# A change to a kernel

A Trainium2 kernel in raw Bass. Each change is traced through the code before it is run; then its result is given, and at the end why.

## The inputs

The reference program's inputs, by name, type and shape:

~~~text
x: float32 [16, 112, 256]
cond_1024: float32 [16, 256]
ctx_1024: float32 [16, 375, 256]
L0_xcond_attn1_wq: float32 [256, 1024]
L0_xcond_attn1_wk: float32 [256, 1024]
L0_xcond_attn1_wv: float32 [256, 1024]
L0_xcond_attn1_wo: float32 [1024, 256]
L0_xcond_attn1_bo: float32 [256]
L0_xcond_attn2_wq: float32 [256, 1024]
L0_xcond_attn2_wk: float32 [256, 1024]
L0_xcond_attn2_wv: float32 [256, 1024]
L0_xcond_attn2_wo: float32 [1024, 256]
L0_xcond_attn2_bo: float32 [256]
L0_xcond_ff_w1: float32 [256, 2048]
L0_xcond_ff_b1: float32 [2048]
L0_xcond_ff_w2: float32 [1024, 256]
L0_xcond_ff_b2: float32 [256]
L0_xcond_norm1_w: float32 [256, 512]
L0_xcond_norm1_b: float32 [512]
L0_xcond_norm2_w: float32 [256, 512]
L0_xcond_norm2_b: float32 [512]
L0_xcond_norm3_w: float32 [256, 512]
L0_xcond_norm3_b: float32 [512]
L0_ffn_router_w: float32 [256, 64]
L0_ffn_shared_gate_w: float32 [256, 128]
L0_ffn_shared_up_w: float32 [256, 128]
L0_ffn_shared_down_w: float32 [128, 256]
L0_ffn_expert_gate_k: float32 [64, 256, 128]
L0_ffn_expert_up_k: float32 [64, 256, 128]
L0_ffn_expert_down_k: float32 [64, 128, 256]
L1_xcond_ln1_w: float32 [256]
L1_xcond_ln1_b: float32 [256]
L1_xcond_ln2_w: float32 [256]
L1_xcond_ln2_b: float32 [256]
L1_xcond_Wq: float32 [1024, 256]
L1_xcond_Wkv: float32 [2048, 256]
L1_xcond_Wo: float32 [256, 1024]
L1_ffn_W1: float32 [8, 256, 1024]
L1_ffn_b1: float32 [8, 1024]
L1_ffn_W2: float32 [8, 1024, 256]
L1_ffn_b2: float32 [8, 256]
L1_ffn_Wr: float32 [256, 8]
L1_ffn_br: float32 [8]
~~~

## The kernel

This version passes the check below. Parts that the changes do not touch are left out, as marked.

~~~python
from contextlib import ExitStack
import concourse.bass as bass
from concourse import mybir
F32 = mybir.dt.float32
I32 = mybir.dt.int32
ALU = mybir.AluOpType
ACT = mybir.ActivationFunctionType
AXX = mybir.AxisListType.X
PE, DVE = mybir.EngineType.PE, mybir.EngineType.DVE
B, T, D = 16, 112, 256
S = 375
H, DH = 16, 64
INNER = H * DH
P = 128
DC = D // P
IC = INNER // P
SC = 125
NS = S // SC
KV = S + T
KC = 122
NK = 4
DFF = 1024
FC = DFF // P
EPS = 1e-5
QSCALE = 1.0 / 8.0
TOK = B * T
RSQRT_SEED = float(0x5F3759DF)
class Tally:
# ... lines 29 to 40 left out
    def enter(self, i, per):
        self.off += self.k
        if self.k:
            self.start, self.k = self.base + self.k, 0
        elif self.start is None:
            self.start = self.base
        self.per = per
        self.base = self.start + i * per
    def leave(self, turns):
        assert self.k == self.per, (self.k, self.per)
        self.base, self.k, self.off = self.start + turns * self.per, 0, self.off + self.k
        self.start = None
class Experts:
    def __init__(self, n, experts, topk, ring, wsize):
        self.n, self.E, self.K, self.R, self.wsize = n, experts, topk, ring, wsize
# ... lines 56 to 61 left out
        self.m2 = i % 2
        self.j = unroll * turn + i
def build(nc, a, out, stop=None):
    with ExitStack() as ctx:
        def sb(name, shape, dt=F32):
            return ctx.enter_context(nc.sbuf_tensor(name, shape, dt))
        def ps(name, shape):
            return ctx.enter_context(nc.psum_tensor(name, shape, F32))
        def sem(name):
            return ctx.enter_context(nc.semaphore(name))
        X = sb("X", [T, B, D])
        W = sb("W", [P, 22528])
        ident = sb("ident", [P, P])
        condT = sb("condT", [P, DC, B])
        cols = sb("cols", [P, 100])
# ... lines 77 to 83 left out
        v1 = sb("v1", [P, 1, INNER])
        qT2 = qT1
        kT2 = sb("kT2", [P, IC, KV])
        v2 = sb("v2", [SC, NK, INNER])
        ctxT = sb("ctxT", [P, DC, KV])
# ... lines 89 to 101 left out
        spreadL = norms[:].rearrange("t i (h d) -> t (i h) d", h=4)
        ctxr, ctxn = (v[0:SC].rearrange("p c n -> p (c n)")[:, 0:NS * D].rearrange("p (c d) -> p c d", c=NS)
                      for v in (kT1, v1))
        latn = R2
        affL = sb("affL", [P, 4, B])
        cst, cmv = sb("cst", [P, 4, 6]), sb("cmv", [P, 4, 2])
        cve, crt, cry = sb("cve", [P, 4]), sb("crt", [P, 4]), sb("cry", [P, 4])
        st, mv = sb("st", [P, B, 6]), sb("mv", [P, B, 2])
        ve, rt, ry = sb("ve", [P, B]), sb("rt", [P, B]), sb("ry", [P, B])
        L0E, L1E = Experts(0, 64, 8, 8, 768), Experts(1, 8, 1, 4, 5376)
        L1RUN = TOK // P + L1E.E - 1
        ones = sb("ones", [P, P])
        before = sb("before", [P, P])
# ... lines 115 to 150 left out
        ids = sb("ids", [P, L0E.NBLK], I32)
        idc = sb("idc", [P, 4], I32)
        st8 = sb("st8", [T, 2, 8], I32)
# ... lines 154 to 159 stand in the diff
        ysb = flat[:, 2304:3328].rearrange("p (u d) -> p u d", u=4)
        shw = W[:, 14336:15104]
# ... lines 162 to 166 left out
        psG = ps("psG", [P, 4, 512])
        psT = ps("psT", [P, 2, 512])
        psO = ps("psO", [P, 2, 512])
# ... lines 170 to 174 left out
        wqL, wkvL, woL = wview(0, 2, 1024), wview(2048, 2, 2048), wview(6144, 8, 256)
        NB, FB = 0, 12
        LN1W, LN1B, LN2W, LN2B = 28, 30, 32, 34
# ... lines 178 to 185 left out
        act_full, act_evac = sem("act_full"), sem("act_evac")
        dve_full, dve_evac = sem("dve_full"), sem("dve_evac")
# ... lines 188 to 192 left out
        dve_step, pool_step = sem("dve_step"), sem("pool_step")
# ... lines 194 to 196 left out
        wL_in, ctxr_in = sem("wL_in"), sem("ctxr_in")
        ctx_stats, lat_stats, lat_ready = sem("ctx_stats"), sem("lat_stats"), sem("lat_ready")
        x3_done = sem("x3_done")
        sh_in = sem("sh_in")
        def wait_apart(eng, s, value):
            value = value if isinstance(value, int) else eng.snap(eng.to_reg(value))
            eng.wait_ge(consts, 1)
            eng.wait_ge(s, value)
        def inverse_root(engine, chain, y, var, t, v):
            chain(engine.tensor_scalar(v, var, EPS, None, ALU.add))
            chain(engine.tensor_scalar(y.bitcast(I32), v.bitcast(I32), -0.5, RSQRT_SEED, ALU.mult, ALU.add))
            for _ in range(3):
                chain(engine.tensor_tensor(t, y, y, ALU.mult))
                chain(engine.tensor_tensor(t, t, v, ALU.mult))
                chain(engine.tensor_scalar(t, t, -0.5, 1.5, ALU.mult, ALU.add))
                chain(engine.tensor_tensor(y, y, t, ALU.mult))
        def inverse_root_column(engine, note, chain, y, var, t, v):
            for i in range(1, 3):
                note(engine.tensor_scalar(v[:, i:i + 1], var, EPS, 64.0 / 4 ** i, ALU.add, ALU.mult))
            chain(engine.tensor_scalar(v[:, 0:1], var, EPS, 64.0, ALU.add, ALU.mult))
            chain(engine.tensor_scalar(y.bitcast(I32), v[:, 0:1].bitcast(I32), -0.5, RSQRT_SEED - 2.0 ** 31, ALU.mult,
                                       ALU.add))
            for i in range(3):
                chain(engine.tensor_scalar(t, y, y, v[:, i:i + 1], ALU.mult, ALU.mult))
                chain(engine.tensor_scalar(y, t, -3.0, y, ALU.add, ALU.mult))
# ... lines 222 to 287 left out
        ACTL_JOBS, DVEL_JOBS = 10, 11
# ... lines 289 to 292 left out
        S0, S1 = Signals(0, L0E.R), Signals(1, L1E.R)
        hd = nc.dram_tensor("normed_rows", (TOK, D), F32, kind="Internal").ap()
# ... lines 295 to 304 left out
        def _(sp):
# ... lines 306 to 323 left out
            sp.dma_start(ctxT[:, :, 0:S], a["ctxT"][0].rearrange("(c p) s -> p c s", p=P)).then_inc(ctx_in, 16)
# ... lines 325 to 333 left out
            def store_rows(r):
                sp.wait_ge(S0.normed, r + 1)
                sp.dma_start(hd.rearrange("(b t) d -> b t d", t=T)[bass.ds(r, 1)].rearrange("o t d -> (o t) d"),
                             hrow[:]).then_inc(S0.h_stored, 16)
            def next_context(b):
                sp.wait_ge(dve_evac, JOBS_BEFORE + DVE_JOBS * b + V2_JOB)
                sp.dma_start(ctxT[:, :, 0:S],
                             a["ctxT"][bass.ds(b + 1, 1)].rearrange("o (c p) s -> p (o c) s", p=P)).then_inc(ctx_in, 16)
            next_context(0)
            with sp.Fori(1, B - 1) as b:
                store_rows(b - 1)
# ... lines 345 to 350 stand in the diff
                sp.wait_ge(s.tables, 1)
                def weights(turn, i, wait):
                    rank = l.R * turn + i
                    if wait:
                        last = sp.value_load(lrow[0:1, bass.ds(rank - l.R, 1)], min_val=0, max_val=l.NBLK)
                        sp.wait_ge(s.y_full, last + 1)
                    e = sp.value_load(rrow[0:1, bass.ds(rank, 1)], min_val=0, max_val=l.E - 1)
                    dst = W[:, RING + i * l.wsize:RING + (i + 1) * l.wsize]
                    sp.dma_start(dst, a["ew0"][bass.ds(e, 1)].rearrange("o p n -> (o p) n")).then_inc(s.ring_in[i], 16)
# ... lines 360 to 379 left out
            def experts1(l, s):
# ... lines 381 to 388 left out
                for e in range(4, l.E):
                    last = sp.value_load(lrow[0:1, e - 4:e - 3], min_val=0, max_val=l.NBLK)
                    sp.wait_ge(s.y_done, last + 1)
                    weights1(e)
                    if e > 4:
                        arrived1(e - 1)
                arrived1(l.E - 1)
# ... lines 396 to 402 stand in the diff
            weights1(1)
            def context_of(b):
                sp.wait_ge(lat_ready, b)
                sp.dma_start(ctxr[:], a["ctx"][bass.ds(b, 1)].rearrange("o (c p) d -> p (o c) d", p=SC)).then_inc(ctxr_in, 16)
            def store_rows1(r):
# ... lines 408 to 413 stand in the diff
                context_of(b)
                store_rows1(b - 3)
# ... lines 416 to 419 left out
            for g in range(0, B, 4):
                sp.wait_ge(S1.combined, g + 4)
                sp.dma_start(out[g:g + 4].rearrange("b t d -> t b d"), X[:, g:g + 4, :]).then_inc(out_done, 16)
            sp.wait_ge(out_done, 16 * B // 4)
        @block.gpsimd
        def _(pool):
            nc.gpsimd.memset(ident[:], 0.0).then_inc(consts, 1)
# ... lines 427 to 441 left out
            def chain(ins):
                ins.then_inc(pool_step, 1)
                wait_apart(pool, pool_step, step.next())
            def note(ins):
                ins.then_inc(pool_step, 1)
                step.next()
            def norm1(b):
                one = bass.ds(b, 1)
                xb = X[:, one, :].rearrange("t o d -> t (o d)")
                chain(nc.gpsimd.tensor_tensor(xs, xb, mu1[:, one].broadcast_to([T, D]), ALU.subtract))
                chain(nc.gpsimd.tensor_tensor(xn, xs, rs1[:, one].broadcast_to([T, D]), ALU.mult))
                nc.gpsimd.tensor_tensor(xnb, xn, rows[:, 0, :], ALU.add)
                nc.gpsimd.tensor_tensor(hn1, xn, rs2[:, one].broadcast_to([T, D]), ALU.mult).then_inc(hn1_ready, 1)
            pool.wait_ge(small_in, 96)
# ... lines 456 to 461 stand in the diff
                nc.gpsimd.tensor_copy(mur[:, bass.ds(r, 1)], mv[0:T, 1, 0:1])
                nc.gpsimd.tensor_copy(rsr[:, bass.ds(r, 1)], ry[0:T, 1:2])
                wait_apart(pool, S0.h_stored, 16 * r + 16)
                chain(nc.gpsimd.tensor_tensor(hrow[:], X[:, bass.ds(r, 1), :].rearrange("t o d -> t (o d)"),
                                              mv[0:T, 1, 0:1].broadcast_to([T, D]), ALU.subtract))
                nc.gpsimd.tensor_tensor(hrow[:], hrow[:], ry[0:T, 1:2].broadcast_to([T, D]), ALU.mult).then_inc(S0.normed, 1)
# ... lines 468 to 476 left out
            def batch(b, first, last):
                if not first:
                    normalise_tile(b - 1)
                wait_apart(pool, dve_evac, JOBS_BEFORE + DVE_JOBS * b + R1_JOB)
# ... lines 481 to 485 left out
                wait_apart(pool, dve_evac, JOBS_BEFORE + DVE_JOBS * b + R2_JOB - 2 * last)
# ... lines 487 to 489 left out
                if not first:
                    wait_apart(pool, S0.scat_a, 16 * L0E.K * b)
            pool.wait_ge(S0.table_filled, 16 * TABLE[0] // P)
            batch(0, True, False)
            with pool.Fori(1, B - 1) as b:
                step.enter(b - 1, 14)
                batch(b, False, False)
# ... lines 497 to 502 stand in the diff
            rows0 = table[0].rearrange("(n p) o -> n (p o)", p=P)
            for i, n in enumerate((P, L0E.NBLK - P)):
                nc.gpsimd.indirect_dma_start(
                    out=idrow[0:n, i, :], out_offset=None, in_=rows0,
                    in_offset=bass.IndirectOffsetOnAxis(ap=gcol[0:n, i:i + 1], axis=0)).then_inc(S0.idrow_in, 16)
            def gathers1(l, s):
                for j in range(L1RUN):
                    if j >= 4:
                        pool.wait_ge(s.xT_full, j - 3)
                    nc.gpsimd.indirect_dma_start(
                        out=xg[:, j % 4, :], out_offset=None, in_=hd,
                        in_offset=bass.IndirectOffsetOnAxis(ap=ids[:, j:j + 1], axis=0)).then_inc(s.xg_in[j % 4], 16)
            def gathers0(l, s):
                for j in range(l.NBLK):
# ... lines 517 to 523 stand in the diff
                pool.wait_ge(s.ids_in, 1)
                if l.n == 0:
# ... lines 526 to 529 left out
                for i in range(4):
                    pool.wait_ge(s.y_stored[i], 16 * len(range(i, run, 4)) + 16)
            def fetch0(b, reuse):
# ... lines 533 to 537 left out
                for k in range(L0E.K):
                    nc.gpsimd.indirect_dma_start(
                        out=yk[:, k, :], out_offset=None, in_=ydram[0],
                        in_offset=bass.IndirectOffsetOnAxis(ap=st8[:, 0, k:k + 1], axis=0)).then_inc(S0.yk_in[0], 16)
            def fetch1():
                pool.wait_ge(S1.slots_ok, B + 1)
                for b in range(B):
# ... lines 545 to 556 stand in the diff
                inverse_root_column(nc.gpsimd, note, chain, r1, var, rt[0:T, 0:1], ve[0:T, 0:3])
                chain(nc.gpsimd.tensor_tensor(left, var, r1, ALU.mult))
                chain(nc.gpsimd.tensor_tensor(left, left, r1, ALU.mult))
                xb = X[:, bass.ds(b, 1), :].rearrange("t o d -> t (o d)")
                nc.gpsimd.tensor_tensor(latn[:], xb, cmv[0:T, 3, 0:1].broadcast_to([T, D]), ALU.subtract)
                inverse_root_column(nc.gpsimd, note, chain, r2, left, rt[0:T, 0:1], ve[0:T, 0:3])
                chain(nc.gpsimd.tensor_tensor(ry[0:T, 2:3], r1, r2, ALU.mult))
                nc.gpsimd.tensor_tensor(latn[:], latn[:], ry[0:T, 2:3].broadcast_to([T, D]), ALU.mult).then_inc(lat_ready, 1)
            def normalise1(r, reuse=True):
# ... lines 566 to 571 left out
                nc.gpsimd.tensor_tensor(hrow[:], hrow[:], ry[0:T, 1:2].broadcast_to([T, D]), ALU.mult).then_inc(S1.normed, 1)
            def scatter1(r, reuse=True):
# ... lines 574 to 576 left out
                nc.gpsimd.tensor_copy(st8[:, 1, 0:1], sloti[:, bass.ds(r, 1), 1:2].rearrange("t o k -> t (o k)"))
                chain(nc.gpsimd.tensor_copy(stt[:, 1:2], tok[:, bass.ds(r, 1)]))
# ... lines 579 to 590 stand in the diff
                if routed:
                    scatter1(b - 3, routed > 1)
                context_rows(b + 1)
# ... lines 594 to 612 left out
        def _(pe):
            act, dve = Tally(), Tally()
            unit, outs, sums = Tally(), Tally(), Tally()
            ca, cd = Tally(), Tally()
            def bank_for_act():
                n = act.next()
                if not (isinstance(n, int) and n <= 2):
                    pe.wait_ge(act_evac, n - 2)
                return psG[:, act.turn, :]
            def bank_for_dve():
                n = dve.next()
                if not (isinstance(n, int) and n <= 2):
                    pe.wait_ge(dve_evac, n - 2)
                return psG[:, 2 + dve.turn, :]
            def evacuated():
                pe.wait_ge(act_evac, act.now())
                pe.wait_ge(dve_evac, dve.now())
# ... lines 630 to 674 left out
            def attention(qT, kT, v, keys, size, spread, banks={}, fill=None):
# ... lines 676 to 720 left out
            def project_T(wt, hT, n0, nchunks, bank):
                for j in range(nchunks):
                    for c in range(DC):
                        mm = nc.tensor.matmul(bank[:, j * T:(j + 1) * T], wt[:, c, n0 + j * P:n0 + (j + 1) * P],
                                              hT[:, c, :], start=(c == 0), stop=(c == DC - 1))
                return mm
            def keys_T(wt, n0, j, src, n, bank):
                for c in range(DC):
                    mm = nc.tensor.matmul(bank[:, 0:n], wt[:, c, n0 + j * P:n0 + (j + 1) * P], src[:, c, 0:n],
                                          start=(c == 0), stop=(c == DC - 1))
                return mm
# ... lines 732 to 783 left out
            first = True
# ... lines 785 to 792 left out
            first = False
# ... lines 794 to 968 left out
            def tables1():
# ... lines 970 to 984 left out
                nc.tensor.transpose(psO[:, 1, 0:NB_], idrowf[0:NB_, 0, :], ident[0:NB_, 0:NB_]).then_inc(S0.idT_full, 1)
# ... lines 986 to 992 left out
            def blocks0(l, s):
# ... lines 994 to 997 left out
                def weights(c, rank):
                    return W[:, bass.ds(RING + (rank % l.R) * l.wsize + 256 * c, 256)]
                def step(turn, i, lo, hi=0):
                    j = At(turn, i, UNROLL)
# ... lines 1002 to 1008 stand in the diff
                    if lo >= 1 and hi < 2:
                        rank = rank_at(i - 1, l)
# ... lines 1011 to 1017 stand in the diff
                    if lo >= 2 and hi < 3:
                        pe.wait_ge(s.h_done, j.j + 1)
                        nc.tensor.transpose(psT[:, j.m2, 0:P], hh[:, j.m2, :], ident[:]).then_inc(s.hT_full, 1)
                    j = At(turn, i - 3, UNROLL)
                    if lo >= 3:
                        pe.wait_ge(s.hT_done, j.j + 1)
                        if not (isinstance(j.j, int) and j.j < 2):
                            pe.wait_ge(s.y_done, j.j - 1)
# ... lines 1026 to 1036 left out
            def blocks1(l, s):
                pe.wait_ge(s.tables, 1)
                pe.sem_inc(s.y_full, 1)
                def step(turn, i, lo, hi=0):
# ... lines 1041 to 1054 left out
                    if lo >= 1 and hi < 2:
                        rank = rank_at((i - 1) % 4, l)
# ... lines 1057 to 1102 left out
            def transpose_kv(b):
                pe.wait_ge(lat_ready, b + 1)
                for c in range(DC):
                    bank = bank_for_act() if c == 0 else bank_for_dve()
                    for i in range(NS):
                        nc.tensor.transpose(bank[:, i * SC:(i + 1) * SC], ctxn[:, i, c * P:(c + 1) * P],
                                            ident[0:SC, 0:SC])
                    nc.tensor.transpose(bank[:, S:KV], latn[:, c * P:(c + 1) * P],
                                        ident[0:T, 0:T]).then_inc(act_full if c == 0 else dve_full, 1)
            def keysL():
                for j in range(IC):
                    if j % 2 == 0:
                        keys_T(wkvL, 0, j, ctxT, KV, bank_for_act()).then_inc(act_full, 1)
                    else:
                        keys_T(wkvL, 0, j, ctxT, KV, bank_for_dve()).then_inc(dve_full, 1)
            def valuesL(c):
                k0, kn = chunks(KV, KC)[c]
                values(wkvL, INNER, ctxT, k0, kn, 0, bank_for_act()).then_inc(act_full, 1)
                values(wkvL, INNER, ctxT, k0, kn, 1, bank_for_dve()).then_inc(dve_full, 1)
            def queriesL():
                lat = ctxT[:, :, S:KV]
                project_T(wqL, lat, 0, 4, bank_for_act()).then_inc(act_full, 1)
                project_T(wqL, lat, 512, 4, bank_for_dve()).then_inc(dve_full, 1)
            def rest_L(r=None):
                valuesL(1)
                queriesL()
                if r is not None:
                    tile_logits1(r)
                valuesL(2)
# ... lines 1132 to 1144 stand in the diff
                else:
                    banks = held(0, 0)
                if routed:
# ... lines 1148 to 1153 stand in the diff
                project_out(woL, oT, IC)
                if routed:
                    tile_T1(b - 1)
                if more:
# ... lines 1158 to 1184 left out
        def _(act):
            jobs, unit, scaled = Tally(), Tally(), Tally()
            def filled(alone=False):
                wait_apart(act, act_full, jobs.next())
                return psG[:, 0 if alone else jobs.turn, :]
# ... lines 1190 to 1198 left out
            def attention(keys, size):
                nb = len(chunks(keys, size))
                u0 = unit.now()
                def exp(s, i):
                    act.wait_ge(max_ready, u0 + 2 * s + i + 1)
                    h = 2 * s + i
                    nc.scalar.activation(probs[:, 2 * (s % 2) + i, 0:keys], psG[0:T, score_banks(s)[i], 0:keys], ACT.Exp,
                                         bias=nmax[:, h:h + 1], accum_out=rsum[:, h:h + 1]).then_inc(probs_ready, 1)
# ... lines 1207 to 1218 left out
            def copy4(dst, scale=None):
                bank = filled()
                kw = {"scale": scale} if scale else {}
                nc.scalar.activation(dst, bank[:, 0:4 * T].rearrange("p (j t) -> p j t", j=4), ACT.Copy,
                                     **kw).then_inc(act_evac, 1)
            def affine(hT, n, b):
                bank = filled()
                for c in range(DC):
                    e = nc.scalar.activation(hT[:, c, :], bank[:, c * T:(c + 1) * T], ACT.Identity,
                                             bias=aff[:, 4 * n + 2 + c, bass.ds(b, 1)],
                                             scale=aff[:, 4 * n + c, bass.ds(b, 1)])
# ... lines 1230 to 1249 left out
            def batch(b, begin, last):
# ... lines 1251 to 1277 left out
                for half in range(2):
                    bank = filled()
                    for j in range(4):
                        f = 4 * half + j
                        e = nc.scalar.activation(gel[:, f, :], bank[:, j * T:(j + 1) * T], ACT.Gelu,
                                                 bias=cols[:, FB + FC + f:FB + FC + f + 1])
                    e.then_inc(act_evac, 1)
# ... lines 1285 to 1294 left out
            def shared():
                s = S0
                for b in range(1, B + 2):
# ... lines 1298 to 1301 left out
                    if b - 2 >= 0:
                        act.wait_ge(s.sh_hT, b - 1)
                        nc.scalar.activation(hhT[:, b % 2, 0:T], psG[:, 3, 0:T], ACT.Copy).then_inc(s.sh_hTc, 1)
            def route(l, s):
                act.wait_ge(s.scores_ok, 1)
# ... lines 1307 to 1313 stand in the diff
                def step(turn, i, lo, hi=0):
                    j = At(turn, i - 1)
                    if lo >= 1 and hi < 2:
                        act.wait_ge(s.gu_full, j.j + 1)
                        nc.scalar.activation(sg[:, j.m2, :], psG[:, 2 + j.m2, 0:P], ACT.Silu).then_inc(s.sg_done, 1)
                    j = At(turn, i - 3)
# ... lines 1320 to 1326 stand in the diff
                    step(0, i, i)
                with act.Fori(1, l.NBLK // 4) as turn:
# ... lines 1329 to 1332 left out
            def blocks1(l, s):
                for i in range(4):
                    act.sem_inc(s.y_stored[i], 16)
                def step(turn, i, lo, hi=0):
                    j = At(turn, i - 2)
                    if lo >= 2:
                        act.wait_ge(s.hT_full, 2 * j.j + 1)
                        nc.scalar.activation(h1T[:, 0:512], psG[:, 2, :], ACT.Copy).then_inc(s.hT_done, 1)
# ... lines 1341 to 1350 left out
                    if lo >= 2:
                        act.wait_ge(s.y_full, j.j + 2)
                        act.wait_ge(s.y_stored[j.m], 16 * j.turn + 16)
                        act.wait_ge(s.y_done, j.j + 2)
# ... lines 1355 to 1364 left out
            def copy_kv(b):
                bank = filled()
                nc.scalar.activation(ctxT[:, 0, 0:S], bank[:, 0:S], ACT.Identity, bias=cols[:, LN1B:LN1B + 1],
                                     scale=cols[:, LN1W:LN1W + 1])
# ... lines 1369 to 1378 stand in the diff
                nc.scalar.activation(v2[0:kn, c, 0:512], bank[0:kn, :], ACT.Copy).then_inc(act_evac, 1)
            def values_queriesL():
                valuesL(0)
                valuesL(1)
# ... lines 1383 to 1406 stand in the diff
            blocks1(L1E, S1)
        @block.vector
        def _(dve):
            jobs, unit, step, halves, gels = Tally(), Tally(), Tally(), Tally(), Tally()
            def chain(ins):
                ins.then_inc(dve_step, 1)
                wait_apart(dve, dve_step, step.next())
            def note(ins):
                ins.then_inc(dve_step, 1)
                step.next()
            def filled(alone=False):
                dve.wait_ge(dve_full, jobs.next())
                return psG[:, 2 if alone else 2 + jobs.turn, :]
# ... lines 1420 to 1467 left out
            def scaled_outputs():
                for g in range(2):
                    done = halves.next()
# ... lines 1471 to 1491 left out
            def attention(keys, size, spread, between=None):
# ... lines 1493 to 1512 left out
            def copy4(dst, scale=None):
                bank = filled()
                src = bank[:, 0:4 * T].rearrange("p (j t) -> p j t", j=4)
                if scale:
                    nc.vector.tensor_scalar(dst, src, scale, None, ALU.mult).then_inc(dve_evac, 1)
                else:
                    nc.vector.tensor_copy(dst, src).then_inc(dve_evac, 1)
# ... lines 1520 to 1563 left out
            def slots(r, i):
# ... lines 1565 to 1579 left out
                if i == 10:
                    settled()
                    note(nc.vector.reciprocal(wsum[:], wsum[:]))
                if i == 12:
# ... lines 1584 to 1589 stand in the diff
                keys2(5, True)
                if not begin:
# ... lines 1592 to 1614 left out
                nc.vector.tensor_tensor(R1[:], bank[0:T, 0:D], xnb, ALU.add).then_inc(dve_evac, 1)
# ... lines 1616 to 1639 left out
                for half in range(2):
                    bank = filled()
                    dve.wait_ge(act_evac, gels.next())
# ... lines 1643 to 1646 left out
                    e.then_inc(dve_evac, 1)
# ... lines 1648 to 1651 left out
                nc.vector.tensor_tensor(X[:, bass.ds(b, 1), :].rearrange("t o d -> t (o d)"), bank[0:T, 0:D], R2b[:],
                                        ALU.add).then_inc(dve_evac, 1)
# ... lines 1654 to 1663 left out
            for t in (jobs, unit, step, halves):
                t.leave(B - 2)
            gels.base, gels.k = JOBS_BEFORE + ACT_JOBS * (B - 1) + 8, 0
# ... lines 1667 to 1672 stand in the diff
                chain(nc.vector.tensor_scalar(ecoli[0:E, :], ecoli[0:E, :], 7, None, ALU.arith_shift_right))
                chain(nc.vector.tensor_copy(ecol[0:E, 1:2], ecoli[0:E, :]))
# ... lines 1675 to 1709 left out
            def compact(b, i):
# ... lines 1711 to 1715 left out
                note(nc.vector.scalar_tensor_tensor(repr_[:], iotaf[0:T, 0:64], tofr[:, i:i + 1], shift[:],
                                                    ALU.is_equal, ALU.mult, accum_out=slofr[:, i:i + 1]))
# ... lines 1718 to 1731 stand in the diff
                for b in range(B):
                    nc.vector.tensor_scalar(hall[:, b, :], X[:, b, :], mur[:, b:b + 1], rsr[:, b:b + 1], ALU.subtract,
                                            ALU.mult).then_inc(s.sh_rows, 1)
                for b in range(B + 3):
# ... lines 1736 to 1747 left out
                    if b == IDS_AT - 1:
                        dve.wait_ge(s.idrow_in, 32)
                        nc.vector.tensor_copy(idrowf[:, 0, :], idrow[:, 0, :])
                        nc.vector.tensor_copy(idrowf[0:L0E.NBLK - P, 1, :], idrow[0:L0E.NBLK - P, 1, :]).then_inc(s.idrow_ok, 1)
                    if b == IDS_AT:
# ... lines 1753 to 1760 stand in the diff
                dve.wait_ge(s.sh_done, B)
            def tile_T1(r):
# ... lines 1763 to 1788 left out
            def tables1():
# ... lines 1790 to 1807 left out
                nc.vector.memset(rt[:, 4:5], 0.0).then_inc(s.scores_ok, 1)
# ... lines 1809 to 1816 left out
                nc.vector.tensor_copy(ids[:, 0:NB_], psO[:, 1, 0:NB_]).then_inc(s.ids_in, 1)
# ... lines 1818 to 1821 left out
            def blocks0(l, s):
                def step(turn, i, lo, hi=0):
# ... lines 1824 to 1830 stand in the diff
                        dve.wait_ge(s.hT_full, j.j + 1)
                        nc.vector.tensor_copy(hhT[:, j.m2, :], psT[:, j.m2, 0:P]).then_inc(s.hT_done, 1)
# ... lines 1833 to 1844 left out
            def blocks1(l, s):
                dve.sem_inc(s.y_done, 1)
                ranks = [dve.alloc_register(f"rank_of_rows{i}") for i in range(4)]
                def bias(i, at, n):
                    rank = dve.snap(ranks[i % 4], min_val=0, max_val=l.E - 1)
                    return W[:, bass.ds((rank + 2) % 4 * l.wsize + at, n)]
                def step(turn, i, lo, hi=0):
# ... lines 1852 to 1870 left out
                    if lo >= 2:
                        dve.wait_ge(s.y_full, j.j + 2)
                        dve.wait_ge(s.y_stored[j.m], 16 * j.turn + 16)
                        nc.vector.tensor_tensor(ysb[:, j.m, :], psO[:, j.m2, 0:D], bias(i - 2, 5120, 256),
                                                ALU.add).then_inc(s.y_done, 1)
# ... lines 1876 to 1883 left out
            def add_rows(b, k):
                if k == 0:
                    wait_apart(dve, S0.yk_in[0], 16 * L0E.K * (b + 1))
                else:
                    wait_apart(dve, dve_step, step.now())
                xb = X[:, bass.ds(b, 1), :].rearrange("t o d -> t (o d)")
                e = nc.vector.scalar_tensor_tensor(xb, yk[:, k, :],
                                                   wgt[:, bass.ds(b, 1), k:k + 1].rearrange("t o k -> t (o k)"),
                                                   xb, ALU.mult, ALU.add)
                if k < L0E.K - 1:
                    e.then_inc(dve_step, 1)
                    step.next()
                else:
                    e.then_inc(S0.combined, 1)
            def combine1():
                for b in range(B):
                    dve.wait_ge(S1.yk_in[b // 4], 64)
# ... lines 1901 to 1907 stand in the diff
                xb = X[:, bass.ds(b, 1), :].rearrange("t o d -> t (o d)")
                wait_apart(dve, S0.combined, b + 1)
                chain(nc.vector.bn_stats(cst[0:T, 3, :], xb))
                nc.vector.bn_aggr(cmv[0:T, 3, :], cst[0:T, 3, :]).then_inc(lat_stats, 1)
            def context_piece(b, s):
                if s in (4, 6, 8):
                    if s == 4:
                        dve.wait_ge(ctxr_in, 16 * b + 16)
                    c = (s - 4) // 2
                    note(nc.vector.bn_stats(cst[0:SC, c, :], ctxr[:, c, :]))
                if s == 10:
                    settled()
                    for c in range(NS):
                        e = nc.vector.bn_aggr(cmv[0:SC, c, :], cst[0:SC, c, :])
                    e.then_inc(ctx_stats, 1)
# ... lines 1923 to 1931 left out
            def copy_kv(b):
                bank = filled()
                nc.vector.tensor_scalar(ctxT[:, 1, 0:S], bank[:, 0:S], cols[:, LN1W + 1:LN1W + 2],
# ... lines 1935 to 1944 stand in the diff
                kn = chunks(KV, KC)[c][1]
                bank = filled()
                nc.vector.tensor_copy(v2[0:kn, c, 512:1024], bank[0:kn, :]).then_inc(dve_evac, 1)
            def rest_L(r=None):
                valuesL(1)
                copy4(qT2[:, 4:8, :], QSCALE)
                if r is not None:
                    choose1(r)
# ... lines 1953 to 1973 stand in the diff
                    valuesL(0)
                    if behind:
                        behind(4)
                bank = filled()
                xb = X[:, bass.ds(b, 1), :].rearrange("t o d -> t (o d)")
                nc.vector.tensor_tensor(xb, bank[0:T, 0:D], xb, ALU.add).then_inc(dve_evac, 1)
                wait_apart(dve, dve_evac, jobs.now())
# ... lines 1981 to 1984 left out
                nc.vector.bn_aggr(mv[0:T, 1, :], st[0:T, 1, :]).then_inc(S0.measured, 1)
# ... lines 1986 to 2055 left out
~~~

## The check

Each version is built for the chip and then run in the instruction-level simulator with its race detector on. The run must end, and the outputs must be finite and agree with the reference within bounds. A version can fail by a data race, a semaphore race, a deadlock, NaN or inf, wrong values, a read of memory that it has not written, or a refusal by the build. The simulator fills memory that was never written with NaN and refuses most reads of bytes that still belong to an earlier tile.

## Change 1, to the kernel above

~~~diff
--- before.py
+++ after.py
@@ -154,6 +154,9 @@
         stt = sb("stt", [T, 2], I32)
         xg = flat[:, 0:1024].rearrange("p (u d) -> p u d", u=4)
         xT = flat[:, 1024:1536].rearrange("p (u c t) -> p u c t", u=2, c=DC)
+        xg0 = W[:, 15104:16128].rearrange("p (u d) -> p u d", u=4)
+        xT0 = W[:, 16128:16640].rearrange("p (u c t) -> p u c t", u=2, c=DC)
+        ysb0 = W[:, 21504:22528].rearrange("p (u d) -> p u d", u=4)
         sg = mlp[:, 1024:1280].rearrange("p (u i) -> p u i", u=2)
         hh = mlp[:, 1280:1536].rearrange("p (u i) -> p u i", u=2)
         hhT = mlp[:, 1536:1792].rearrange("p (u i) -> p u i", u=2)
@@ -345,6 +348,7 @@
                 next_context(b)
             store_rows(B - 2)
             sp.wait_ge(dve_evac, BLOCK1_JOBS)
+            sp.dma_start(ctxr[:], a["ctx"][0].rearrange("(c p) d -> p c d", p=SC)).then_inc(ctxr_in, 16)
             sp.dma_start(shw, a["shw"]).then_inc(sh_in, 16)
             store_rows(B - 1)
             def experts0(l, s):
@@ -396,7 +400,6 @@
             sp.dma_start(wqL, a["wqL"].rearrange("(c p) n -> p c n", p=P)).then_inc(wL_in, 16)
             sp.dma_start(wkvL, a["wkvL"].rearrange("(c p) n -> p c n", p=P)).then_inc(wL_in, 16)
             sp.dma_start(woL, a["woL"].rearrange("(c p) n -> p c n", p=P)).then_inc(wL_in, 16)
-            sp.dma_start(ctxr[:], a["ctx"][0].rearrange("(c p) d -> p c d", p=SC)).then_inc(ctxr_in, 16)
             experts0(L0E, S0)
             sp.wait_ge(S0.y_full, L0E.NBLK + 1)
             weights1(0)
@@ -408,6 +411,7 @@
                 sp.wait_ge(S1.normed, r + 1)
                 sp.dma_start(hd.rearrange("(b t) d -> b t d", t=T)[bass.ds(r, 1)].rearrange("o t d -> (o t) d"),
                              hrow[:]).then_inc(S1.h_stored, 16)
+            sp.wait_ge(S0.normed, B + 1)
             context_of(1)
             context_of(2)
             with sp.Fori(3, B) as b:
@@ -456,6 +460,14 @@
             pool.wait_ge(x_in, 16)
             pool.wait_ge(stats_done, 1)
             norm1(0)
+            def context_rows(b, done=None):
+                wait_apart(pool, ctx_stats, b + 1)
+                inverse_root(nc.gpsimd, chain, cry[:, 0:NS], cmv[:, 0:NS, 1], crt[:, 0:NS], cve[:, 0:NS])
+                for c in range(NS):
+                    e = nc.gpsimd.tensor_scalar(ctxn[:, c, :], ctxr[:, c, :], cmv[0:SC, c, 0:1], cry[0:SC, c:c + 1],
+                                            ALU.subtract, ALU.mult)
+                    if done and c == NS - 1:
+                        e.then_inc(done, 1)
             def normalise_tile(r):
                 wait_apart(pool, S0.measured, r + 1)
                 inverse_root_column(nc.gpsimd, note, chain, ry[0:T, 1:2], mv[0:T, 1, 1:2], rt[0:T, 1:2], ve[0:T, 4:7])
@@ -497,6 +509,7 @@
             step.leave(B - 2)
             batch(B - 1, False, True)
             normalise_tile(B - 1)
+            context_rows(0, S0.normed)
             scatter_tile(B - 1)
             pool.wait_ge(S0.tables, 1)
             pool.wait_ge(S0.scat_a, 16 * L0E.K * B)
@@ -517,7 +530,7 @@
                     if j >= 4:
                         pool.wait_ge(s.xT_full, j - 3)
                     nc.gpsimd.indirect_dma_start(
-                        out=xg[:, j % 4, :], out_offset=None, in_=hd,
+                        out=xg0[:, j % 4, :], out_offset=None, in_=hd,
                         in_offset=bass.IndirectOffsetOnAxis(ap=ids[:, j:j + 1], axis=0)).then_inc(s.xg_in[j % 4], 16)
             def experts(l, s):
                 pool.wait_ge(s.h_stored, 16 * B + (16 if l.n == 0 else 0))
@@ -545,12 +558,6 @@
                     nc.gpsimd.indirect_dma_start(
                         out=hall[:, b, :], out_offset=None, in_=ydram[1],
                         in_offset=bass.IndirectOffsetOnAxis(ap=sloti[:, b, 0:1], axis=0)).then_inc(S1.yk_in[b // 4], 16)
-            def context_rows(b):
-                wait_apart(pool, ctx_stats, b + 1)
-                inverse_root(nc.gpsimd, chain, cry[:, 0:NS], cmv[:, 0:NS, 1], crt[:, 0:NS], cve[:, 0:NS])
-                for c in range(NS):
-                    nc.gpsimd.tensor_scalar(ctxn[:, c, :], ctxr[:, c, :], cmv[0:SC, c, 0:1], cry[0:SC, c:c + 1],
-                                            ALU.subtract, ALU.mult)
             def latents(b):
                 wait_apart(pool, lat_stats, b + 1)
                 var, r1, r2, left = cmv[0:T, 3, 1:2], ry[0:T, 3:4], ry[0:T, 1:2], ry[0:T, 0:1]
@@ -579,12 +586,12 @@
                 nc.gpsimd.indirect_dma_start(
                     out=table[1], out_offset=bass.IndirectOffsetOnAxis(ap=st8[:, 1, 0:1], axis=0),
                     in_=stt[:, 1:2], in_offset=None).then_inc(S1.scat_a, 16)
-            context_rows(0)
             experts(L0E, S0)
             pool.wait_ge(S1.table_filled, 16)
             fetch0(0, False)
             def batchL(b, turned, routed):
-                latents(b)
+                if not isinstance(b, int) or b:
+                    latents(b)
                 fetch0(b + 1, True)
                 if turned:
                     normalise1(b - 2, turned > 1)
@@ -1002,7 +1009,7 @@
                     if hi < 1:
                         pe.wait_ge(s.xg_in[j.m], 16 * (j.turn + 1))
                         for c in range(DC):
-                            mm = nc.tensor.transpose(psG[:, j.m2, c * P:(c + 1) * P], xg[:, j.m, c * P:(c + 1) * P],
+                            mm = nc.tensor.transpose(psG[:, j.m2, c * P:(c + 1) * P], xg0[:, j.m, c * P:(c + 1) * P],
                                                      ident[:])
                         mm.then_inc(s.xT_full, 1)
                     j = At(turn, i - 1, UNROLL)
@@ -1011,7 +1018,7 @@
                         pe.wait_ge(s.xT_done, j.j + 1)
                         pe.wait_ge(s.loaded, rank + 1)
                         for c in range(DC):
-                            mm = nc.tensor.matmul(psG[:, 2 + j.m2, 0:256], xT[:, j.m2, c, :], weights(c, rank),
+                            mm = nc.tensor.matmul(psG[:, 2 + j.m2, 0:256], xT0[:, j.m2, c, :], weights(c, rank),
                                                   start=(c == 0), stop=(c == DC - 1))
                         mm.then_inc(s.gu_full, 1)
                     j = At(turn, i - 2, UNROLL)
@@ -1132,13 +1139,34 @@
                 valuesL(3)
                 if r is not None:
                     tile_ranks1(r)
+            def transpose_context(b):
+                pe.wait_ge(S0.normed, B + b + 1)
+                for c in range(DC):
+                    bank = bank_for_act() if c == 0 else bank_for_dve()
+                    for i in range(NS):
+                        mm = nc.tensor.transpose(bank[:, i * SC:(i + 1) * SC], ctxn[:, i, c * P:(c + 1) * P],
+                                                 ident[0:SC, 0:SC])
+                    mm.then_inc(act_full if c == 0 else dve_full, 1)
+            def transpose_latents(b):
+                pe.wait_ge(lat_ready, b + 1)
+                for c in range(DC):
+                    bank = bank_for_act() if c == 0 else bank_for_dve()
+                    nc.tensor.transpose(bank[:, 0:T], latn[:, c * P:(c + 1) * P],
+                                        ident[0:T, 0:T]).then_inc(act_full if c == 0 else dve_full, 1)
             pe.wait_ge(wL_in, 48)
-            transpose_kv(0)
+            transpose_context(0)
             evacuated()
-            keysL()
-            valuesL(0)
-            rest_L()
-            transpose_kv(1)
+            for j in range(0, IC, 2):
+                keys_T(wkvL, 0, j, ctxT, S, bank_for_act()).then_inc(act_full, 1)
+                keys_T(wkvL, 0, j + 1, ctxT, S, bank_for_dve()).then_inc(dve_full, 1)
+            for c in range(NK - 1):
+                valuesL(c)
+            transpose_latents(0)
+            evacuated()
+            queriesL()
+            project_T(wkvL, ctxT[:, :, S:KV], 0, 4, bank_for_act()).then_inc(act_full, 1)
+            project_T(wkvL, ctxT[:, :, S:KV], 512, 4, bank_for_dve()).then_inc(dve_full, 1)
+            valuesL(NK - 1)
             def batchL(b, more, more2, routed=True):
                 if more:
                     banks = held(2, 2)
@@ -1148,6 +1176,9 @@
                     banks["T"] = (S0.ranks_read, B + b - 1)
                 attention(qT2, kT2, v2, KV, KC, spreadL, banks)
                 dve.skip()
+                if not routed:
+                    transpose_kv(1)
+                    evacuated()
                 if more:
                     keysL()
                     valuesL(0)
@@ -1307,7 +1338,7 @@
                 nc.scalar.activation(off1, off1, ACT.Exp).then_inc(s.exps, 1)
             def store(l, s, j):
                 act.dma_start(ydram[l.n].rearrange("(j p) d -> j p d", p=P)[bass.ds(j.j, 1)].rearrange("o p d -> (o p) d"),
-                              ysb[:, j.m, :]).then_inc(s.y_stored[j.m], 16)
+                              (ysb if l.n else ysb0)[:, j.m, :]).then_inc(s.y_stored[j.m], 16)
             def blocks0(l, s):
                 for i in range(4):
                     act.sem_inc(s.y_stored[i], 16)
@@ -1320,7 +1351,7 @@
                     if lo >= 3:
                         act.wait_ge(s.y_full, j.j + 2)
                         act.wait_ge(s.y_stored[j.m], 16 * j.turn + 16)
-                        nc.scalar.activation(ysb[:, j.m, :], psO[:, j.m2, 0:D], ACT.Copy).then_inc(s.y_done, 1)
+                        nc.scalar.activation(ysb0[:, j.m, :], psO[:, j.m2, 0:D], ACT.Copy).then_inc(s.y_done, 1)
                         act.wait_ge(s.y_done, j.j + 1)
                         store(l, s, j)
                 for i in range(4):
@@ -1369,10 +1400,18 @@
                 nc.scalar.activation(ctxT[:, 0, S:KV], bank[:, S:KV], ACT.Identity,
                                      bias=affL[:, 2, bass.ds(b, 1)],
                                      scale=affL[:, 0, bass.ds(b, 1)]).then_inc(act_evac, 1)
-            def keysL():
+            def copy_context():
+                bank = filled()
+                nc.scalar.activation(ctxT[:, 0, 0:S], bank[:, 0:S], ACT.Identity, bias=cols[:, LN1B:LN1B + 1],
+                                     scale=cols[:, LN1W:LN1W + 1]).then_inc(act_evac, 1)
+            def copy_latents(b):
+                bank = filled()
+                nc.scalar.activation(ctxT[:, 0, S:KV], bank[:, 0:T], ACT.Identity, bias=affL[:, 2, b:b + 1],
+                                     scale=affL[:, 0, b:b + 1]).then_inc(act_evac, 1)
+            def keysL(n=KV):
                 for j in range(0, IC, 2):
                     bank = filled()
-                    nc.scalar.activation(kT2[:, j, :], bank[:, 0:KV], ACT.Copy).then_inc(act_evac, 1)
+                    nc.scalar.activation(kT2[:, j, 0:n], bank[:, 0:n], ACT.Copy).then_inc(act_evac, 1)
             def valuesL(c):
                 kn = chunks(KV, KC)[c][1]
                 bank = filled()
@@ -1383,24 +1422,31 @@
                 copy4(qT2[:, 0:4, :], QSCALE)
                 valuesL(2)
                 valuesL(3)
-            copy_kv(0)
-            keysL()
-            values_queriesL()
-            copy_kv(1)
-            def batchL(b, more, more2):
+            copy_context()
+            keysL(S)
+            for c in range(NK - 1):
+                valuesL(c)
+            copy_latents(0)
+            copy4(qT2[:, 0:4, :], QSCALE)
+            copy4(kT2[:, 0:4, S:KV])
+            valuesL(NK - 1)
+            def batchL(b, more, more2, first=False):
                 attention(KV, KC)
+                if first:
+                    copy_kv(1)
                 if more:
                     keysL()
                     values_queriesL()
                 if more2:
                     copy_kv(b + 2)
-            with act.Fori(0, B - 2) as b:
-                jobs.enter(b, ACTL_JOBS)
-                unit.enter(b, 16)
-                scaled.enter(b, 2)
+            batchL(0, True, True, True)
+            with act.Fori(1, B - 2) as b:
+                jobs.enter(b - 1, ACTL_JOBS)
+                unit.enter(b - 1, 16)
+                scaled.enter(b - 1, 2)
                 batchL(b, True, True)
             for t in (jobs, unit, scaled):
-                t.leave(B - 2)
+                t.leave(B - 3)
             batchL(B - 2, True, False)
             batchL(B - 1, False, False)
             route(L1E, S1)
@@ -1584,6 +1630,14 @@
                     settled()
                     nc.vector.tensor_scalar(wgt[:, bass.ds(r, 1), :].rearrange("t o k -> t (o k)"), topr[:], wsum[:],
                                             None, ALU.mult)
+            def measure_context(b):
+                dve.wait_ge(ctxr_in, 16 * b + 16)
+                for c in range(NS):
+                    e = nc.vector.bn_stats(cst[0:SC, c, :], ctxr[:, c, :])
+                chain(e)
+                for c in range(NS):
+                    e = nc.vector.bn_aggr(cmv[0:SC, c, :], cst[0:SC, c, :])
+                e.then_inc(ctx_stats, 1)
             def batch(b, begin, last):
                 self_max(0)
                 self_max(1)
@@ -1667,6 +1721,8 @@
             batch(B - 1, False, True)
             for i in range(2):
                 measure_tile(B - 1, i)
+            chain(nc.vector.memset(cmv[:], 0.0))
+            measure_context(0)
             def blocks_of_experts(s, E):
                 dve.wait_ge(s.counts_full, 1)
                 chain(nc.vector.tensor_scalar(ecoli[0:E, :], psG[0:E, 0, 0:1], float(P - 1), None, ALU.add))
@@ -1718,14 +1774,6 @@
                 if i == 7:
                     settled()
                     nc.vector.tensor_tensor(sl, sl, slofr[:], ALU.add).then_inc(S0.compact, 1)
-            def measure_context(b):
-                dve.wait_ge(ctxr_in, 16 * b + 16)
-                for c in range(NS):
-                    e = nc.vector.bn_stats(cst[0:SC, c, :], ctxr[:, c, :])
-                chain(e)
-                for c in range(NS):
-                    e = nc.vector.bn_aggr(cmv[0:SC, c, :], cst[0:SC, c, :])
-                e.then_inc(ctx_stats, 1)
             def shared():
                 s = S0
                 dve.wait_ge(s.normed, B)
@@ -1753,8 +1801,6 @@
                         dve.wait_ge(s.idT_full, 1)
                         nc.vector.tensor_copy(ids[:, 0:P], psO[:, 0, 0:P])
                         nc.vector.tensor_copy(ids[:, P:L0E.NBLK], psO[:, 1, 0:L0E.NBLK - P]).then_inc(s.ids_in, 1)
-                    if b == 3:
-                        measure_context(0)
                     if 2 <= b < 14:
                         for i in (2 * (b - 2), 2 * (b - 2) + 1):
                             compact(i // 8, i % 8)
@@ -1824,7 +1870,7 @@
                     j = At(turn, i)
                     if hi < 1:
                         dve.wait_ge(s.xT_full, j.j + 1)
-                        nc.vector.tensor_copy(xT[:, j.m2], psG[:, j.m2, 0:DC * P].rearrange(
+                        nc.vector.tensor_copy(xT0[:, j.m2], psG[:, j.m2, 0:DC * P].rearrange(
                             "p (c t) -> p c t", c=DC)).then_inc(s.xT_done, 1)
                     j = At(turn, i - 2)
                     if lo >= 2 and hi < 3:
@@ -1901,7 +1947,6 @@
                     nc.vector.scalar_tensor_tensor(X[:, b, :], hall[:, b, :], wgt[:, b, 0:1], X[:, b, :], ALU.mult,
                                                    ALU.add).then_inc(S1.combined, 1)
             tables0()
-            chain(nc.vector.memset(cmv[:], 0.0))
             shared()
             blocks0(L0E, S0)
             def measure_latents(b):
@@ -1935,10 +1980,27 @@
                                         cols[:, LN1B + 1:LN1B + 2], ALU.mult, ALU.add)
                 nc.vector.tensor_scalar(ctxT[:, 1, S:KV], bank[:, S:KV], affL[:, 1, bass.ds(b, 1)],
                                         affL[:, 3, bass.ds(b, 1)], ALU.mult, ALU.add).then_inc(dve_evac, 1)
-            def keysL(behind=None):
+            def copy_context():
+                bank = filled()
+                nc.vector.tensor_scalar(ctxT[:, 1, 0:S], bank[:, 0:S], cols[:, LN1W + 1:LN1W + 2],
+                                        cols[:, LN1B + 1:LN1B + 2], ALU.mult, ALU.add).then_inc(dve_evac, 1)
+            def copy_latents(b):
+                bank = filled()
+                nc.vector.tensor_scalar(ctxT[:, 1, S:KV], bank[:, 0:T], affL[:, 1, b:b + 1], affL[:, 3, b:b + 1],
+                                        ALU.mult, ALU.add).then_inc(dve_evac, 1)
+            def latents0():
+                wait_apart(dve, lat_stats, 1)
+                var, r1, r2, left = cmv[0:T, 3, 1:2], ry[0:T, 3:4], ry[0:T, 1:2], ry[0:T, 0:1]
+                inverse_root_column(nc.vector, note, chain, r1, var, rt[0:T, 0:1], ve[0:T, 0:3])
+                chain(nc.vector.tensor_scalar(left, var, r1, r1, ALU.mult, ALU.mult))
+                inverse_root_column(nc.vector, note, chain, r2, left, rt[0:T, 0:1], ve[0:T, 0:3])
+                chain(nc.vector.tensor_tensor(ry[0:T, 2:3], r1, r2, ALU.mult))
+                nc.vector.tensor_scalar(latn[:], X[:, 0, :], cmv[0:T, 3, 0:1], ry[0:T, 2:3], ALU.subtract,
+                                        ALU.mult).then_inc(lat_ready, 1)
+            def keysL(behind=None, n=KV):
                 for j in range(1, IC, 2):
                     bank = filled()
-                    nc.vector.tensor_copy(kT2[:, j, :], bank[:, 0:KV]).then_inc(dve_evac, 1)
+                    nc.vector.tensor_copy(kT2[:, j, 0:n], bank[:, 0:n]).then_inc(dve_evac, 1)
                     if behind:
                         behind(j // 2)
             def valuesL(c):
@@ -1953,21 +2015,30 @@
                 valuesL(2)
                 valuesL(3)
             chain(nc.vector.memset(cum1, 0.0))
-            for k in range(L0E.K):
+            copy_context()
+            keysL(None, S)
+            for k in range(4):
+                add_rows(0, k)
+            valuesL(0)
+            for k in range(4, L0E.K):
                 add_rows(0, k)
             measure_latents(0)
-            copy_kv(0)
-            keysL()
+            latents0()
+            valuesL(1)
+            valuesL(2)
+            copy_latents(0)
+            copy4(qT2[:, 4:8, :], QSCALE)
+            copy4(kT2[:, 4:8, S:KV])
+            valuesL(NK - 1)
             for k in range(L0E.K):
                 add_rows(1, k)
             measure_latents(1)
             measure_context(1)
-            valuesL(0)
-            rest_L()
-            copy_kv(1)
             def batchL(b, more, more2, more3, turned=True):
                 attention(KV, KC, spreadL, (lambda s: context_piece(b + 2, s)) if more2 else None)
                 jobs.skip()
+                if not turned:
+                    copy_kv(1)
                 if more:
                     behind = (lambda i: ahead(b + 2, more3, i)) if more2 else None
                     keysL(behind)
~~~

### Trace

1. Hunks in order.
 - New views over `W`: `xg0` 15104..16128, `xT0` 16128..16640, `ysb0` 21504..22528.
 - SP: the first `ctxr` load moves up to just after `BLOCK1_JOBS`. A wait `S0.normed >= B + 1` goes before `context_of(1)`.
 - Pool: `context_rows` moves up and gets a `done` increment. `context_rows(0, S0.normed)` runs before `scatter_tile(B - 1)`. `gathers0` writes `xg0`. `latents(0)` is dropped.
 - PE: `blocks0` reads `xg0` and `xT0`. The latent prologue is split into context and latent parts. `transpose_kv(1)` moves from before `batchL(0)` to after its attention.
 - ACT: `ysb0`; split copies; batch 0 peeled, with loop tallies shifted.
 - DVE: `cmv` memset and `measure_context(0)` move up; `xT0`; split copies; `latents0`; `copy_kv(1)` after attention when `not turned`.

2. Do the new `W` views meet the expert weights? `weights1` places by `(rank + 2) % 4 * 5376`: expert 0 at 10752..16128, expert 1 at 16128..21504. These cover `xg0` and `xT0`, but SP first waits `S0.y_full >= L0E.NBLK + 1`, after the last gate/up matmul. `ysb0` starts at 21504, where the four-slot ring ends. The base `RING` is left out, so its lower end cannot be checked; the printed views show no clash.

3. Is context 0 overwritten too early? `ctxr` is read by DVE statistics, then by Pool. `normalise_tile(B-1)` takes `S0.normed` to B, and the last tensor_scalar of `context_rows(0)` takes it to B+1. `context_of(1)` sits behind B+1 and `lat_ready >= 1`. Both readers are covered. `cmv` is zeroed with a chained wait before its aggregates.

4. Who raises `lat_ready`? DVE for batch 0, Pool from batch 1. Pool's `latents(1)` waits `lat_stats >= 2`, raised by `measure_latents(1)`, later than `latents0` on the strictly FIFO Vector queue. The increments therefore come in order. `latents0` writes ry, rt and ve after `shared()` has waited `normed >= B`, and Pool's next use follows `lat_stats` 2.

5. Do the prologue jobs pair up? PE gives each side: context 1, keys 4, values 3, latents 1, queries 1, latent keys 1, values 1, which is 12. ACT takes 1+4+3+1+1+1+1 = 12; DVE the same. Chunks of 122 end at 122, 244, 366 and 487; the first three lie inside S = 375, so they need no latents. The latent columns 375..487 of `kT2` come from the two `copy4` calls. DVE reaches `latents0` after `valuesL(0)` without needing the PE latents, so no cycle appears. The body of `held` is left out, so how batch 0 waits for its last copies is not visible.

6. ACT peel: `Fori(1, B - 2)` has 13 turns; `enter(b - 1, ...)` and `leave(B - 3)` agree. The first turn folds batch 0's count into `start`.

7. The moved `transpose_kv(1)` reads `ctxn[:, i, ...]` and `latn`, after `pe.wait_ge(lat_ready, 2)`. The question is whether Pool can write context 2 into the single `ctxn` before that read. First the old order: `transpose_kv(1)` was issued before attention 0, and DVE ran `copy_kv(1)`, waiting on `dve_full`, before its attention 0. Any statistic DVE produced in attention 0 therefore came after the transposes.

8. Now the new order. DVE batch 0 runs `attention(KV, KC, spreadL, (lambda s: context_piece(b + 2, s)) if more2 else None)`, and only afterwards `if not turned: copy_kv(1)`. With b = 0 the pieces are for context 2: s = 4 waits `ctxr_in >= 48`, s = 10 raises `ctx_stats` to 3.

9. Can `ctxr_in` reach 48 there? SP's `context_of(2)` waits `lat_ready >= 2`. Pool's batch 0 ends in `context_rows(1)`, which waits `ctx_stats >= 2`; `measure_context(1)` raised that before attention 0. Pool then enters `batchL(1)`, whose `latents(1)` needs `lat_stats >= 2`, also raised before attention 0, and makes `lat_ready` 2. No PE transpose of batch 1 is required. The load lands and the statistics finish inside attention 0.

10. Pool batch 1 goes on: `fetch0(2, True)`, no normalise or scatter, then `context_rows(2)`. Part of `fetch0` is left out; its reuse concerns `yk`, consumed by `add_rows(1, k)` before attention 0, and no printed line ties it to a transpose. `context_rows(2)` waits `ctx_stats >= 3`, satisfied at DVE's s = 10, runs the root chain, and writes `ctxn[:, c, :]` for c = 0..2.

11. Meanwhile PE still has the rest of attention 0 to do, then `transpose_kv(1)`, whose only data wait is `lat_ready >= 2`. That is a lower bound already met; it does not hold Pool back. `evacuated()` after it orders PE only. Nothing from `act_full`, `dve_full` or either evacuation of job `kv(1)` reaches Pool before its write. The Pool write of context 2 and the PE read of context 1 in `ctxn` are unordered.

12. Does another wait close it? Reaching s = 10 on DVE proves only scores up to about that head, not the transposes issued after the whole attention. `latn` is safer: `latents(2)` needs `lat_stats` 3, which comes from `ahead(2, ...)` behind `keysL`, after `copy_kv(1)`. In later batches `transpose_kv(b+2)` ends a batch and DVE copies it before the next attention, so the gap is at batch 1 only. The Trainium architecture page of the Trainium skill states that engines run independently and that unsynchronised access to one memory is a real hazard.

13. Weighing: counts, tallies and the new `W` views hold as far as printed. The fault is in `ctxn`: Pool's `context_rows(2)` against PE's `transpose_kv(1)`, with no ordering on any schedule. Mixed contexts in batch 1 could also give wrong values, but the race detector should report the unordered pair first. Forecast: a data race.

Verdict before the run: it fails with a data race (chance of passing: 8 in 100).

### Result

The version failed with a data race.

~~~text
RaceCondition: Single-core race (core 0)
READ(v1) without proper synchronization with prior op WRITE(v1) which is Pool instruction #790, but this READ is only synchronized with Pool instructions through #766.
Prior Instruction I-2118 :  PL TensorScalarPtr wait:S[pool_step]>=289 out=[dt.float32@v1_set:[[1024, 125], [1, 256]]] in=[dt.float32@kT1_set:[[896, 125], [1, 256]], dt.float32@cmv_set:[[8, 125], [1, 1]], dt.float32@cry_set:[[4, 125], [1, 1]]] op0=AluOpType.subtract reverse0=False op1=AluOpType.mult reverse1=False apply_transpose=False is_tensor_scalar_addr=False is_scalar_tensor_tensor=False is_tensor_tensor_scan=False negate_second_output=False 
Current Instruction I-6095 :  PE Matmult wait:S[act_evac]>=267 out=[dt.float32@psG_set:[[2048, 128], [1, 125]]] in=[dt.float32@ident_set:[[128, 125], [1, 125]], dt.float32@v1_set:[[1024, 125], [1, 128]]] start_tensor_calc=True stop_tensor_calc=True is_transpose=True tile_size=(128, 128) tile_position=(0, 0) 
~~~

## Trying a fix

Step 11 found it. `Pool instruction #790`, waiting `pool_step>=289`, is likely the first `ctxn` write of `context_rows(2)`; the PE read of `v1`, waiting `act_evac>=267`, is likely in `transpose_kv(1)`, synchronized only through #766 by `lat_ready`. Pool needs a signal sent after that read.

~~~diff
--- before.py
+++ after.py
@@ -598,4 +598,6 @@
                 if routed:
                     scatter1(b - 3, routed > 1)
+                if not isinstance(b, int) or b:
+                    wait_apart(pool, S0.normed, B + 2)
                 context_rows(b + 1)
             for b in range(4):
@@ -1180,4 +1182,5 @@
                     transpose_kv(1)
                     evacuated()
+                    pe.sem_inc(S0.normed, 1)
                 if more:
                     keysL()
~~~

After `evacuated()`, the copies of context 1 prove its transposes complete, so `S0.normed` at B + 2 orders Pool's next `ctxn` write. PE has already waited for B + 1, so the added increment follows all counted ones. Pool has issued `latents(1)` and `fetch0(2, True)` before waiting, so no cycle appears. Left-out uses of `S0.normed`, and later faults hidden by this race, remain the risk; a pass is likely. Chance of passing: 77 in 100.

The patched version passed the check.

The pass confirms that the signal on `S0.normed` orders the reported pair without a deadlock; it does not show that either hunk is needed alone, and the patched version was not run on a chip. The patch cures the fault and keeps the moved transposes. It gives up the overlap of `context_rows(2)` with attention 0 and with the copies of context 1.

## Why change 1 failed

A wait for at least a count holds back the engine that waits, never another engine that raised the count. The Trainium skill's architecture page says that the engines run independently and that unsynchronised access to one memory is a real hazard. Before the change DVE ran `copy_kv(1)` ahead of attention 0, so the `ctx_stats` increment from inside attention 0 followed the reads. After the change the reads come behind attention 0, and no signal that Pool waits for before `context_rows(2)` writes `ctxn` follows them. A chip could transpose batch 2's context for batch 1 (not run).

The trace in hindsight. The forecast was right. Steps 7 to 11 decided it, and they hold. Step 12 rests partly on left-out lines: the body of `ahead`, for its claim about `latn`, and PE's `transpose_kv` at the end of a batch, for its claim about later batches, are not printed. Steps 2, 5 and 10 also named left-out code: `RING`, `held` and part of `fetch0`. The patched version's pass shows that the check finds no fault in these places; it proves nothing for a chip. The wrong values in step 13 were not seen in a run. No run showed a second fault.

To carry over. When a consumer is moved later than work it used to precede, list every statistic or signal that lets the producer refill the buffer, and check that one that the producer waits for still follows the consumer's read; a lower-bound wait on the consumer's side never holds the producer back.
